# A change to a kernel

A Trainium2 kernel in raw Bass. Each change is traced through the code before it is run; then its result is given, and at the end why.

## The inputs

From the reference program:

~~~python
kernel_name = 'mk_conv_seq_d1_conv_nhwc192_e599f2'
_drawn_inputs = setup_inputs
def setup_inputs(seed: int = 0):
    np.random.seed(seed)
    _w = jnp.asarray
    def _rec_inputs():
        import jax
        import jax.numpy as jnp
        _gk = jax.random.key(seed)
        x = 7.572e-06 + 1 * jax.random.normal(jax.random.fold_in(_gk, 1), (16, 56, 56, 192), jnp.float32)
        return x
    x = _rec_inputs()
    def _L0_conv_setup():
        import jax, jax.numpy as jnp
        import numpy as np
        WS = 7
        SHIFT = 3
        NH = 6
        def layernorm(x, w, b, eps=1e-05):
            mu = jnp.mean(x, axis=-1, keepdims=True)
            var = jnp.var(x, axis=-1, keepdims=True)
            return (x - mu) * jax.lax.rsqrt(var + eps) * w + b
        key = jax.random.key(seed)
        ks = jax.random.split(key, 8)
        B, H, W, C = (16, 56, 56, 192)
        hid = 4 * C
        s = lambda k, shape, fan: jax.random.normal(k, shape, jnp.float32) * fan ** (-0.5)
        return {'x': jax.random.normal(ks[0], (B, H, W, C), jnp.float32), 'ln1_w': jnp.ones((C,), jnp.float32), 'ln1_b': jnp.zeros((C,), jnp.float32), 'qkv_w': s(ks[1], (C, 3 * C), C), 'qkv_b': jnp.zeros((3 * C,), jnp.float32), 'proj_w': s(ks[2], (C, C), C), 'proj_b': jnp.zeros((C,), jnp.float32), 'ln2_w': jnp.ones((C,), jnp.float32), 'ln2_b': jnp.zeros((C,), jnp.float32), 'mlp_w1': s(ks[3], (C, hid), C), 'mlp_b1': jnp.zeros((hid,), jnp.float32), 'mlp_w2': s(ks[4], (hid, C), hid), 'mlp_b2': jnp.zeros((C,), jnp.float32)}
    _L0_conv_all = _L0_conv_setup()
    _L0_conv_in = {k: v for k, v in _L0_conv_all.items() if k in ('ln1_w', 'ln1_b', 'qkv_w', 'qkv_b', 'proj_w', 'proj_b', 'ln2_w', 'ln2_b', 'mlp_w1', 'mlp_b1', 'mlp_w2', 'mlp_b2', )}
    del _L0_conv_all
    return {
        "x": x,
        "L0_conv_ln1_w": _L0_conv_in["ln1_w"],
        "L0_conv_ln1_b": _L0_conv_in["ln1_b"],
        "L0_conv_qkv_w": _L0_conv_in["qkv_w"],
        "L0_conv_qkv_b": _L0_conv_in["qkv_b"],
        "L0_conv_proj_w": _L0_conv_in["proj_w"],
        "L0_conv_proj_b": _L0_conv_in["proj_b"],
        "L0_conv_ln2_w": _L0_conv_in["ln2_w"],
        "L0_conv_ln2_b": _L0_conv_in["ln2_b"],
        "L0_conv_mlp_w1": _L0_conv_in["mlp_w1"],
        "L0_conv_mlp_b1": _L0_conv_in["mlp_b1"],
        "L0_conv_mlp_w2": _L0_conv_in["mlp_w2"],
        "L0_conv_mlp_b2": _L0_conv_in["mlp_b2"],
    }
def setup_inputs(seed=0):
    import zlib
    import numpy as np
    out = dict(_drawn_inputs(seed))
    spreads = {'L0_conv_ln1_w': (1.0, 0.2),
     'L0_conv_ln1_b': (0.0, 0.1),
     'L0_conv_qkv_b': (0.0, 0.1),
     'L0_conv_proj_b': (0.0, 0.1),
     'L0_conv_ln2_w': (1.0, 0.2),
     'L0_conv_ln2_b': (0.0, 0.1),
     'L0_conv_mlp_b1': (0.0, 0.1),
     'L0_conv_mlp_b2': (0.0, 0.1)}
    factors = {}
    for name, (base, spread) in spreads.items():
        noise = np.random.default_rng([zlib.crc32(name.encode()), seed]).standard_normal(out[name].shape)
        drawn = base * np.exp(spread * noise) if base else spread * noise
        out[name] = jnp.asarray(drawn.astype(out[name].dtype))
    for name, factor in factors.items():
        out[name] = (out[name] * factor).astype(out[name].dtype)
    return out
~~~

## The kernel

This version passes the check below. Parts that the changes do not touch are left out, as marked.

~~~python
from contextlib import ExitStack
import numpy as np
import concourse.bass as bass
from concourse import mybir
ALU = mybir.AluOpType
ACT = mybir.ActivationFunctionType
AX = mybir.AxisListType
F32 = mybir.dt.float32
F32R = mybir.dt.float32r
IMAGES, SIDE, C = 16, 56, 192
WS, SHIFT, HEADS = 7, 3, 6
HD = C // HEADS
TOK = WS * WS
ROWS_W = SIDE // WS
GROUPS = IMAGES * ROWS_W
WIN = ROWS_W
PAIRS = WIN // 2
EVEN = TOK + 1
N = WIN * EVEN
WIDE = 64
M = WIN * TOK
COLS = WIN * WIDE
HID = 4 * C
KC = HID // 128
A, B = 128, C - 128
# ... lines 26 to 32 stand in the diff
        def sb(name, shape, dt=F32):
            return ctx.enter_context(nc.sbuf_tensor(name, shape, dt))
        def sem(name):
            return ctx.enter_context(nc.semaphore(name))
        ident = sb("ident", [128, 128])
        raw = sb("raw", [128, 2, HID])
        wqkv = sb("wqkv", [128, 4, 3 * C], F32R)
        wproj = sb("wproj", [128, 4, C], F32R)
        w1 = sb("w1", [128, 4, HID], F32R)
        w2 = sb("w2", [128, KC, 4, 128], F32R)
        lnw = sb("lnw", [128, 2, 2])
# ... lines 44 to 61 stand in the diff
        qB = sb("qB", [64, N + WIDE - EVEN])
        kA = sb("kA", [128, WIN, 4, TOK])
        kB = sb("kB", [64, WIN, 2, TOK])
        vd = sb("vd", [128, PAIRS, 3, 2, 2, HD])
        prob = sb("prob", [128, PAIRS, HEADS, 64])
        mx = sb("mx", [128, PAIRS, HEADS])
# ... lines 68 to 88 stand in the diff
        V = 3
        S = (5, 2, 0, 1)
        T2 = 6
        H = (5, 2, 7, 6, 3, 4)
        Y = (5, 2)
        TY = (5, 2)
        T1 = 3
        TP = (0, 1, 7, 6)
        PV = (0, 1)
        PROJ = (3, 7)
# ... lines 99 to 107 left out
        zeroed = sem("zeroed")
# ... lines 109 to 112 left out
        bn2, mv2_done, ve2_done, rs2_done, z2_done = map(sem, ("bn2", "mv2_done", "ve2_done", "rs2_done", "z2_done"))
# ... lines 114 to 131 left out
        oh_ready = sem("oh_ready")
        ol_ready = sem("ol_ready")
        proj_done = sem("proj_done")
        x2_done = sem("x2_done")
# ... lines 136 to 139 left out
        y_done = sem("y_done")
        yT_ready = sem("yT_ready")
        ty_done = sem("ty_done")
        yo_done = sem("yo_done")
        def wait(eng, s, per_group, group, k):
# ... lines 145 to 167 stand in the diff
            with eng.Fori(0, (last - 2) // 2) as j:
                body(j * 2 + 3, 1)
                body(j * 2 + 4, 0)
            for i in range(last + 1, GROUPS + 1):
                body(i, i % 2)
        def attends(i):
            return not isinstance(i, int) or i < GROUPS
        def feeds(i):
            return not isinstance(i, int) or i > 0
        def more(i):
            return not isinstance(i, int) or i < GROUPS - 1
        def normalise(eng, i, half):
            wait(eng, p_rcp, 2, i, half + 1)
            for p in (2 * half, 2 * half + 1):
                eng.tensor_tensor(prob[:, p, :, 0:TOK], prob[:, p, :, 0:TOK],
                                  rcp[:, p, :].unsqueeze(2).broadcast_to([128, HEADS, TOK]), ALU.mult)\
                   .then_inc(p_norm[half], 1)
        def hidden_low(eng, prev, m):
            wait(eng, gh_ready, KC, prev, m + 1)
            wait(eng, y_done, 2, prev - 1, 2)
            own, n = (1, KC - GL_POOL) if m >= GL_POOL else (0, GL_POOL)
            eng.tensor_tensor(gl[:, m, :], g[:, m, :], gh[:, m, :].bitcast(F32), ALU.subtract).then_inc(gl_ready[own], 1)
# ... lines 190 to 194 left out
        QKV_ORDER = ((0, 128), (C, C + 128), (A, C), (C + A, 2 * C), (2 * C, 3 * C))
# ... lines 196 to 199 left out
        def _(sp):
            nload = 0
            def const(dst, src):
                nonlocal nload
                sp.dma_start(dst, src).then_inc(consts_loaded, 16)
                nload += 1
# ... lines 206 to 215 stand in the diff
                for lo, hi in segments:
                    cols = slice(at, at + hi - lo)
                    at += hi - lo
# ... lines 219 to 225 stand in the diff
                    const(dst[0:B, n, 1:2], column(src, A, B))
                    const(dst[B:128, n, 1:2], column(src, A, B))
            for t, lo, p0, n in ((0, 0, 0, 128), (1, C, 0, 128), (2, A, 0, 64), (2, C + A, 64, 64),
                                 (3, 2 * C, 0, 128), (4, 2 * C + A, 0, 64)):
                const(bias[p0:p0 + n, t:t + 1], column(qkv_b, lo, n))
            for k in range(KC):
                const(bias[:, 5 + k:6 + k], column(mlp_b1, 128 * k, 128))
            const(projb[:, :], row(proj_b))
            const(b2[:, 0:1], column(mlp_b2, 0, A))
            const(b2[0:B, 1:2], column(mlp_b2, A, B))
# ... lines 236 to 238 left out
            sp.wait_ge(w_lo, 1)
            sp.wait_ge(bias_mm, 1)
            load_raw(mlp_w1, ((0, HID),))
            load_x(0, 1, 1)
            sp.wait_ge(w_lo, 2)
            sp.wait_ge(bias_mm, 2)
            load_raw(proj_w, ((0, C),))
            sp.wait_ge(w_lo, 3)
            sp.dma_start(raw[:, :, :].rearrange("p a n -> p (a n)")[:, 0:KC * C]
                         .rearrange("p (k n) -> p k n", n=C),
                         mlp_w2.rearrange("(k p) n -> p k n", p=128)).then_inc(raw_loaded, 16)
            def body(i, parity):
                if not isinstance(i, int) or i < GROUPS - 2:
                    nxt = i + 2
                    wait(sp, z1_done, 1, i, 1)
                    wait(sp, xb_done, 1, i, 1)
                    load_x((nxt // ROWS_W), nxt % ROWS_W, parity)
# ... lines 256 to 263 stand in the diff
            sp.wait_ge(stored[1], 16 * MOVES * (GROUPS // 2))
# ... lines 265 to 271 stand in the diff
                pool.wait_ge(twice_ready, n + 1)
                pool.affine_select(out=twice[:, :], in_=twice[:, :], compare_op=ALU.not_equal, fill=1.0, base=-B * n,
                                   pattern=[[-1, B]], channel_multiplier=1).then_inc(twice_ready, 1)
            pool.wait_ge(ident_ready, 1)
            pool.affine_select(out=ident[:, :], in_=ident[:, :], compare_op=ALU.not_equal, fill=1.0, base=0,
# ... lines 277 to 285 stand in the diff
            pool.wait_ge(consts_loaded, 16 * NCONST)
            def add_proj_bias(grp, parity):
# ... lines 288 to 294 stand in the diff
                wait(pool, used, 1, grp - 1, 1)
                pool.tensor_tensor(ve[:, :], mv[:, :, 1], eps[:, :], ALU.add).then_inc(ve_done, 1)
                wait(pool, ve_done, 1, grp, 1)
                pool.tensor_tensor(rs[:, :], ve[:, :], mhalf[:, :], ALU.pow).then_inc(rs_done, 1)
            rstd(mv1, ve1, rs1, mv1_done, ve1_done, rs1_done, 0, z1_done)
            add_proj_bias(0, 0)
            rstd(mv1, ve1, rs1, mv1_done, ve1_done, rs1_done, 1, z1_done)
            def body(i, parity):
                prev = i - 1
                if feeds(i):
                    for m in range(GL_POOL):
                        hidden_low(pool, prev, m)
                if attends(i):
                    normalise(pool, i, 0)
                    rstd(mv2, ve2, rs2, mv2_done, ve2_done, rs2_done, i, z2_done)
                    if more(i + 1):
                        rstd(mv1, ve1, rs1, mv1_done, ve1_done, rs1_done, i + 2, z1_done)
                if more(i):
                    add_proj_bias(i + 1, 1 - parity)
            iterations(pool, body)
        @block.vector
        def _(dve):
            dve.wait_ge(pads_ready, 1)
            def norm_stats(src, st, mv, bn, mv_done, grp):
                for p in range(PAIRS):
                    last = dve.bn_stats(st[:, p, :], src[:, p, :])
                last.then_inc(bn, 1)
                wait(dve, bn, 1, grp, 1)
                dve.nop(nofuse=True)
                for p in range(PAIRS):
                    last = dve.bn_aggr(mv[:, p, :], st[:, p, :])
                last.then_inc(mv_done, 1)
            def norm_apply(src, mv, rs, z, grp, mv_done, rs_done, z_done):
                wait(dve, rs_done, 1, grp, 1)
                wait(dve, mv_done, 1, grp, 1)
                for p in range(PAIRS):
                    last = dve.tensor_scalar(z[:, p, :], src[:, p, :], mv[:, p, 0:1], rs[:, p:p + 1],
# ... lines 332 to 344 stand in the diff
                norm_stats(xin[:, parity, :, :], st1, mv1, bn1, mv1_done, grp)
            def apply1(grp, parity):
                wait(dve, t1_done, 1, grp - 1, 1)
                norm_apply(xin[:, parity, :, :], mv1, rs1, z1, grp, mv1_done, rs1_done, z1_done)
            dve.wait_ge(consts_loaded, 16 * NCONST)
            stats1(0, 0)
            apply1(0, 0)
            for stage, (w, cols, n) in enumerate(((wqkv, 3 * C, 0), (w1, HID, 1), (wproj, C, None))):
                dve.wait_ge(raw_loaded, 16 * sum(RAWS[:stage + 1]))
                if n is not None:
                    dve.wait_ge(bias_mm, stage + 1)
                    for part in range(2):
                        last = dve.tensor_scalar(raw[:, part, 0:cols], raw[:, part, 0:cols], lnw[:, n, part:part + 1],
                                                 None, ALU.mult)
                    last.then_inc(raw_scaled, 1)
                    dve.wait_ge(raw_scaled, stage + 1)
                for part in range(2):
                    last = dve.tensor_copy(w[:, 2 * part, :], raw[:, part, 0:cols])
                last.then_inc(w_hi, 1)
                dve.wait_ge(w_hi, stage + 1)
                for part in range(2):
                    last = dve.tensor_tensor(w[:, 2 * part + 1, :], raw[:, part, 0:cols],
                                             w[:, 2 * part, :].bitcast(F32), ALU.subtract)
                last.then_inc(w_lo, 1)
                if n == 0:
                    dve.tensor_tensor(biasf[:, 0:4], ps[:, 0, 0:4], bias[:, 0:4], ALU.add)
# ... lines 371 to 376 left out
            raw2 = raw[:, :, :].rearrange("p a n -> p (a n)")[:, 0:KC * C].rearrange("p (k n) -> p k n", n=C)
            dve.tensor_copy(w2[:, :, 0, :], raw2[:, :, 0:A])
            dve.tensor_copy(w2[:, :, 3, 0:B], raw2[:, :, A:C])
            dve.tensor_copy(w2[:, :, 2, 0:B], raw2[:, :, A:C]).then_inc(w_hi, 1)
            dve.wait_ge(w_hi, 4)
            dve.tensor_tensor(w2[:, :, 1, :], raw2[:, :, 0:A], w2[:, :, 0, :].bitcast(F32), ALU.subtract)
            dve.tensor_tensor(w2[:, :, 2, B:128], raw2[:, :, A:C], w2[:, :, 2, 0:B].bitcast(F32), ALU.subtract)\
               .then_inc(w_lo, 1)
            dve.wait_ge(bias_ready, 2)
            low_parts(T1, zh1, zl1, zh1_done, zl1_done, 0)
            stats1(1, 1)
            def scores(i, pairs):
                wait(dve, pt_done, PAIRS, i - 1, PAIRS)
                for p in pairs:
                    s = ps[:, S[p], 0:HEADS * TOK].rearrange("p (h k) -> p h k", k=TOK)
# ... lines 392 to 394 left out
                    dve.tensor_tensor(prob[:, p, :, 0:TOK], s,
                                      mx[:, p, :].unsqueeze(2).broadcast_to([128, HEADS, TOK]), ALU.subtract)\
                       .then_inc(s_sub, 1)
            def hidden(prev, m):
                wait(dve, g_done, KC, prev, m + 1)
                wait(dve, y_done, 2, prev - 1, 2)
# ... lines 401 to 407 stand in the diff
                    wait(dve, stored[parity], 16 * MOVES, prev // 2, 0)
                wait(dve, ty_done, 2, prev, half + 1)
                residual(half, TY[half], x2, yo[:, parity, :, :], yo_done)
            def row_sums(i, half):
                wait(dve, p_exp, 2, i, half + 1)
                pairs = slice(2 * half, 2 * half + 2)
                dve.tensor_reduce(psum_row[:, pairs, :], prob[:, pairs, :, 0:TOK], AX.X, ALU.add).then_inc(p_sum, 1)
                wait(dve, p_sum, 2, i, half + 1)
                dve.reciprocal(rcp[:, pairs, :], psum_row[:, pairs, :]).then_inc(p_rcp, 1)
            def body(i, parity):
                prev = i - 1
                if attends(i):
                    scores(i, (0, 1))
                if feeds(i):
                    low_parts(T2, zh2, zl2, zh2_done, zl2_done, prev)
                if attends(i):
                    scores(i, (2, 3))
                if more(i):
                    apply1(i + 1, 1 - parity)
                if feeds(i):
# ... lines 428 to 430 left out
                            hidden_low(dve, prev, m)
                if attends(i):
                    row_sums(i, 0)
                    row_sums(i, 1)
                    normalise(dve, i, 1)
                if more(i):
                    low_parts(T1, zh1, zl1, zh1_done, zl1_done, i + 1)
# ... lines 438 to 448 stand in the diff
                    result(prev, 1 - parity, 1)
                if attends(i):
                    wait(dve, xb_done, 1, i, 1)
                    wait(dve, yo_done, 2, i - 1, 2)
                    wait(dve, z2_done, 1, i - 1, 1)
                    for half in range(2):
                        wait(dve, proj_done, 2, i, half + 1)
                        residual(half, PROJ[half], xb, x2, x2_done)
                    wait(dve, x2_done, 2, i, 2)
                    norm_stats(x2, st2, mv2, bn2, mv2_done, i)
                    if more(i + 1):
                        stats1(i + 2, parity)
                    wait(dve, t2_done, 1, i - 1, 1)
                    norm_apply(x2, mv2, rs2, z2, i, mv2_done, rs2_done, z2_done)
            iterations(dve, body)
        @block.scalar
        def _(act):
            act.wait_ge(pads_ready, 1)
# ... lines 467 to 491 stand in the diff
            def values(i):
                wait(act, v_done, 1, i, 1)
                wait(act, pv_done, 2, i - 1, 2)
                vps = ps[:, V:V + 2, :].rearrange("p b (q n) -> p (b q) n", n=256)
                for w in range(2):
                    for par in range(2):
                        src = vps[64 * w:64 * w + 64, :, 0:C].rearrange("p q (j e d) -> p q j e d", j=3, e=2)
                        last = act.activation(vd[64 * par:64 * par + 64, :, :, w, par, :], src[:, :, :, par, :],
                                              ACT.Copy)
                last.then_inc(v_ready, 1)
            high_parts(T1, zh1, t1_done, zh1_done, 0)
            queries_and_keys(0)
            def body(i, parity):
                prev = i - 1
                if attends(i):
                    values(i)
                if feeds(i):
# ... lines 509 to 511 left out
                    act.activation(spare[:, :], ident[0:1, 0:1], ACT.Gelu).then_inc(spare_done, 1)
                    for m in range(KC):
                        wait(act, h_done, KC, prev, m + 1)
                        wait_hidden_low(act, prev - 1, m)
                        act.activation(g[:, m, :], ps[:, H[m], 0:M], ACT.Gelu, bias=biasf[:, 5 + m:6 + m])\
                           .then_inc(g_done, 1)
                if attends(i):
                    for half in range(2):
                        pairs = slice(2 * half, 2 * half + 2)
                        wait(act, s_sub, PAIRS, i, 2 * half + 2)
                        act.activation(prob[:, pairs, :, 0:TOK], prob[:, pairs, :, 0:TOK], ACT.Exp, scale=SCALE)\
                           .then_inc(p_exp, 1)
                if attends(i):
                    wait(act, pv_done, 2, i - 1, 2)
                    for p in range(PAIRS):
                        wait(act, pt_done, PAIRS, i, p + 1)
                        act.activation(pt[:, p, :, :, :],
                                       ps[:, TP[p], 0:384].rearrange("p (j w q) -> p j w q", j=3, w=2)[:, :, :, 0:TOK],
                                       ACT.Copy).then_inc(pt_ready, 1)
                if more(i):
                    wait(act, v_done, 1, i, 1)
                    high_parts(T1, zh1, t1_done, zh1_done, i + 1)
                if feeds(i):
# ... lines 535 to 549 stand in the diff
            iterations(act, body)
        @block.tensor
        def _(pe):
            pe.wait_ge(pads_ready, 1)
            pe.wait_ge(ident_ready, 2)
            pe.wait_ge(twice_ready, 3)
            pe.wait_ge(consts_loaded, 16 * NCONST)
# ... lines 557 to 564 stand in the diff
                    pe.matmul(ps[0:m, bank, col:col + 1], raw[:, 0, c0:c0 + m], lnb[:, n, 0:1], start=True, stop=False)
                    last = pe.matmul(ps[0:m, bank, col:col + 1], raw[0:64, 1, c0:c0 + m], lnb[0:64, n, 1:2],
                                     start=False, stop=True)
                last.then_inc(bias_mm, 1)
# ... lines 569 to 571 left out
            transposes(T1, z1, t1_done)
            pe.wait_ge(raw_loaded, 16 * (RAWS[0] + RAWS[1]))
# ... lines 574 to 590 stand in the diff
                wait(pe, zl1_done, 2, i, 2)
                wait(pe, ol_ready, 4, i - 1, 4)
                for t in (1, 0, 2):
                    project(ps[:, QK[t], 0:N], zh1, zl1, wqkv, lambda w, part: w[:, part, 128 * t:128 * t + 128])\
                        .then_inc(qk_done, 1)
            def v(i):
# ... lines 597 to 603 stand in the diff
                    if pairs[0] == 0:
                        wait(pe, qk_ready, 2, i, 1 if lo == 0 else 2)
                        if lo:
                            pe.nop(nofuse=True)
                    for p in pairs:
                        if lo == 0 and p < 2:
                            wait(pe, yo_done, 2, i - 2, p + 1)
                        for w in range(2):
                            c0, r = (2 * p + w) * EVEN, slice(64 * w, 64 * w + 64)
                            last = pe.matmul(ps[r, S[p], lo * TOK:(lo + n) * TOK], q[:, c0:c0 + WIDE],
                                             k[:, 2 * p + w, :, :].rearrange("p h k -> p (h k)"), start=True, stop=True)
                        if lo:
                            last.then_inc(s_done, 1)
            def mlp1(prev):
                def chunk(m, passes, waits={}):
                    return project(ps[:, H[m], 0:M], zh2, zl2, w1, lambda w, part: w[:, part, 128 * m:128 * m + 128],
                                   passes=passes, waits=waits)
                wait(pe, zh2_done, 2, prev, 1)
                for m in range(2):
                    if attends(prev + 1):
# ... lines 624 to 629 left out
                for m in range(2, KC):
                    if m == 4 and attends(prev + 1):
                        wait(pe, v_ready, 1, prev + 1, 1)
                    chunk(m, range(5)).then_inc(h_done, 1)
            def mlp2_high(prev):
                for part, halves in ((0, (0, 1)), (1, (2,))):
                    wait(pe, g_done, KC, prev, part + 1)
                    for k in range(KC):
                        wait(pe, gh_ready, KC, prev, k + 1)
                        for half in halves:
                            pe.matmul(ps[:, Y[part], 0:M], w2[:, k, half, :], gh[:, k, :],
                                      start=(k == 0 and half == halves[0]), stop=False)
            def mlp2_low(prev, part):
                for k in range(KC):
                    wait_hidden_low(pe, prev, k)
                    last = pe.matmul(ps[:, Y[part], 0:M], w2[:, k, 3 * part, :], gl[:, k, :], start=False,
                                     stop=(k == KC - 1))
                last.then_inc(y_done, 1)
            def turn_result(prev):
# ... lines 649 to 656 stand in the diff
            def turn_probs(i):
                for p in range(PAIRS):
# ... lines 659 to 661 left out
                    for j in range(3):
                        last = pe.transpose(ps[:, TP[p], 128 * j:128 * j + 128],
                                            prob[:, p, 2 * j:2 * j + 2, :].rearrange("p h k -> p (h k)"), ident[:, :])
                    last.then_inc(pt_done, 1)
            def pv(i):
                wait(pe, v_ready, 1, i, 1)
                for p in range(PAIRS):
                    wait(pe, pt_ready, PAIRS, i, p + 1)
# ... lines 670 to 677 stand in the diff
                        last.then_inc(pv_done, 1)
            def proj(i):
                if more(i):
                    wait(pe, zl1_done, 2, i + 1, 2)
                for p in range(PAIRS):
# ... lines 683 to 690 stand in the diff
            def body(i, parity):
                prev = i - 1
                if attends(i):
                    v(i)
                    s(i, (0, 1))
                if feeds(i):
                    wait(pe, z2_done, 1, prev, 1)
                    wait(pe, x2_done, 2, prev, 2)
                    if attends(i):
                        wait(pe, qk_ready, 2, i, 2)
                    transposes(T2, z2, t2_done)
                if attends(i):
                    s(i, (2, 3))
                if feeds(i):
# ... lines 705 to 707 left out
                if more(i):
                    wait(pe, z1_done, 1, i + 1, 1)
                    if feeds(i):
                        wait(pe, g_done, KC, prev, KC)
                    else:
                        wait(pe, v_ready, 1, i, 1)
                    transposes(T1, z1, t1_done)
                if attends(i):
                    turn_probs(i)
                if feeds(i):
                    mlp2_low(prev, 1)
                if attends(i):
                    pv(i)
                if feeds(i):
                    turn_result(prev)
                if attends(i):
                    proj(i)
                if more(i):
                    qk(i + 1)
            iterations(pe, body)
_INS = ["x"] + ["L0_conv_" + n for n in ("ln1_w", "ln1_b", "qkv_w", "qkv_b", "proj_w", "proj_b", "ln2_w", "ln2_b",
                                         "mlp_w1", "mlp_b1", "mlp_w2", "mlp_b2")]
def kernel(**inputs):
# ... lines 731 to 738 left out
    out = nc.dram_tensor("out", (IMAGES, SIDE, SIDE, C), F32, kind="ExternalOutput").ap()
# ... lines 740 to 742 left out
~~~

## The check

Each version is built for the chip and then run in the instruction-level simulator with its race detector on. The run must end, and the outputs must be finite and agree with the reference within bounds. A version can fail by a data race, a semaphore race, a deadlock, NaN or inf, wrong values, a read of memory that it has not written, or a refusal by the build. The simulator fills memory that was never written with NaN and refuses most reads of bytes that still belong to an earlier tile. The race detector takes semaphore waits and drains, with what follows from them, as order. Queue order serves between TensorE's matmuls and transposes, except in the row-tile case below; on another engine it does not order a compute instruction's write after an earlier compute instruction's read, whatever the distance. It also counts as data races, when nothing orders them, two engines on one PSUM bank and 32-partition quadrant, reads included; two matmuls from different row tiles of one tiling mode into one bank and quadrant; and two Pool instructions in which different Q7 cores both read or both write the same 16 partitions, the cores being counted from each operand's start partition. A wait on an engine's compute instruction covers its earlier compute instructions. Most reads of SBUF or PSUM bytes last written under another tensor's name are refused, padding included.

## Change 1, to the kernel above

~~~diff
--- before.py
+++ after.py
@@ -26,7 +26,8 @@
 SCALE = float(HD) ** -0.5
 EPS = 1e-5
 GL_POOL = 4
-MOVES = 2 * (WIN + 1)
+PART = M // PAIRS
+MOVES = 5
 def swin_kernel(nc, x, ln1_w, ln1_b, qkv_w, qkv_b, proj_w, proj_b, ln2_w, ln2_b, mlp_w1, mlp_b1, mlp_w2,
                 mlp_b2, out):
     with ExitStack() as ctx:
@@ -44,18 +45,18 @@
         lnb = sb("lnb", [128, 2, 2])
         bias = sb("bias", [128, 5 + KC])
         biasf = sb("biasf", [128, 5 + KC])
-        projb = sb("projb", [128, C])
+        projb = sb("projb", [PART, C])
         b2 = sb("b2", [128, 2])
         twice = sb("twice", [128, B])
-        mhalf = sb("mhalf", [128, PAIRS])
-        eps = sb("eps", [128, PAIRS])
-        xin = sb("xin", [128, 2, PAIRS, C])
-        xb = sb("xb", [128, PAIRS, C])
-        st1 = sb("st1", [128, PAIRS, 6])
-        mv1 = sb("mv1", [128, PAIRS, 2])
-        ve1 = sb("ve1", [128, PAIRS])
-        rs1 = sb("rs1", [128, PAIRS])
-        z1 = sb("z1", [128, PAIRS, C])
+        mhalf = sb("mhalf", [PART, PAIRS])
+        eps = sb("eps", [PART, PAIRS])
+        xin = sb("xin", [PART, 2, PAIRS, C])
+        xb = sb("xb", [PART, PAIRS, C])
+        st1 = sb("st1", [PART, PAIRS, 6])
+        mv1 = sb("mv1", [PART, PAIRS, 2])
+        ve1 = sb("ve1", [PART, PAIRS])
+        rs1 = sb("rs1", [PART, PAIRS])
+        z1 = sb("z1", [PART, PAIRS, C])
         zh1 = sb("zh1", [128, 2, COLS], F32R)
         zl1 = sb("zl1", [128, COLS], F32R)
         qA = sb("qA", [128, N + WIDE - EVEN])
@@ -68,21 +69,21 @@
         psum_row = sb("psum_row", [128, PAIRS, HEADS])
         rcp = sb("rcp", [128, PAIRS, HEADS])
         pt = sb("pt", [128, PAIRS, 3, 2, TOK])
-        oh = sb("oh", [128, 2, COLS], F32R)
-        ol = sb("ol", [128, COLS], F32R)
-        x2 = sb("x2", [128, PAIRS, C])
-        st2 = sb("st2", [128, PAIRS, 6])
-        mv2 = sb("mv2", [128, PAIRS, 2])
-        ve2 = sb("ve2", [128, PAIRS])
-        rs2 = sb("rs2", [128, PAIRS])
-        z2 = sb("z2", [128, PAIRS, C])
+        oh = sb("oh", [128, 2, M], F32R)
+        ol = sb("ol", [128, M], F32R)
+        x2 = sb("x2", [PART, PAIRS, C])
+        st2 = sb("st2", [PART, PAIRS, 6])
+        mv2 = sb("mv2", [PART, PAIRS, 2])
+        ve2 = sb("ve2", [PART, PAIRS])
+        rs2 = sb("rs2", [PART, PAIRS])
+        z2 = sb("z2", [PART, PAIRS, C])
         zh2 = sb("zh2", [128, 2, M], F32R)
         zl2 = sb("zl2", [128, M], F32R)
         g = sb("g", [128, KC, M])
         gh = sb("gh", [128, KC, M], F32R)
         gl = sb("gl", [128, KC, M], F32R)
-        yT = sb("yT", [128, 2, COLS])
-        yo = sb("yo", [128, 2, PAIRS, C])
+        yT = sb("yT", [128, 2, M])
+        yo = sb("yo", [PART, 2, PAIRS, C])
         spare = sb("spare", [1, 1])
         ps = ctx.enter_context(nc.psum_tensor("ps", [128, 8, 512], F32))
         QK = (0, 1, 6)
@@ -145,23 +146,35 @@
             v = group * per_group + k
             if not isinstance(v, int) or v > 0:
                 eng.wait_ge(s, v)
-        def pair_of(buf, pair):
-            return buf[:, 2 * WIDE * pair:2 * WIDE * (pair + 1)]
-        def windows(cols, n=EVEN, stride=WIDE):
+        def span(p):
+            return slice(PART * p, PART * (p + 1))
+        def windows(cols, stride=WIDE, n=EVEN):
             return cols.rearrange("p (w t) -> p w t", t=stride)[:, :, 0:n]
-        def of_half(cols, half):
-            return windows(cols, TOK)[:, WIN // 2 * half:WIN // 2 * (half + 1), :]
+        def in_windows(cols, stride):
+            return cols.rearrange("p (w t) -> p w t", t=stride)[:, :, 0:TOK]\
+                       .rearrange("p w (r c) -> p w r c", c=WS)
+        def in_rows(cols):
+            return cols.rearrange("p (r w c) -> p w r c", r=WS, w=WIN)
+        def views(bank):
+            if bank == T1:
+                return in_rows, lambda cols: in_windows(cols, WIDE)
+            return lambda cols: cols, lambda cols: cols
+        def half_rows(cols, half):
+            return cols.rearrange("p (r c) -> p r c", r=WS)[:, :, SIDE // 2 * half:SIDE // 2 * (half + 1)]
         def outputs(half, part):
-            return windows(ps[:, PV[half], part * N // 2:(part + 1) * N // 2], TOK, EVEN)
+            return ps[:, PV[half], part * M // 2:(part + 1) * M // 2].rearrange("p (r c) -> p r c", r=WS)
         def moves(image_rows, win_row):
             top = (image_rows * SIDE + win_row * WS + SHIFT) * SIDE
             low = (image_rows * SIDE + ((win_row + 1) % ROWS_W) * WS) * SIDE
-            for w in range(WIN):
-                at = 64 * (w % 2)
-                for c0, nc_ in (((WS * w + SHIFT, WS),) if w < WIN - 1 else ((WS * w + SHIFT, WS - SHIFT), (0, SHIFT))):
-                    for r0, nr in ((top, WS - SHIFT), (low, SHIFT)):
-                        yield at, nr * nc_, w // 2, (r0 + c0) * C, [[SIDE * C, nr], [C, nc_], [1, C]]
-                        at += nr * nc_
+            turn = (WS - SHIFT) * SIDE - SHIFT
+            for lo, hi, src in ((0, turn, top + SHIFT), (turn, M - SHIFT, low), (M - SHIFT, M, top)):
+                while lo < hi:
+                    blk, at = divmod(lo, PART)
+                    whole = 0 if at else (hi - lo) // PART
+                    n, blocks = (PART, whole) if whole else (min(hi - lo, PART - at), 1)
+                    yield at, n, slice(blk, blk + blocks), src * C, [[C, n], [PART * C, blocks], [1, C]]
+                    lo += n * blocks
+                    src = src + n * blocks
         def iterations(eng, body, last=GROUPS - 4):
             for i in range(3):
                 body(i, i % 2)
@@ -206,10 +219,10 @@
             def column(v, lo, n):
                 return bass.AP(v.tensor, v.offset + lo, [[1, n], [1, 1]])
             def row(v):
-                return bass.AP(v.tensor, v.offset, [[0, 128], [1, C]])
+                return bass.AP(v.tensor, v.offset, [[0, PART], [1, C]])
             def load_x(g_row, win_row, parity):
-                for p0, np_, pair, off, ap in moves(g_row, win_row):
-                    sp.dma_start(xin[p0:p0 + np_, parity, pair, :], bass.AP(x.tensor, off, ap))\
+                for p0, np_, blocks, off, ap in moves(g_row, win_row):
+                    sp.dma_start(xin[p0:p0 + np_, parity, blocks, :], bass.AP(x.tensor, off, ap))\
                       .then_inc(x_loaded[parity], 16)
             def load_raw(w, segments):
                 at = 0
@@ -219,7 +232,7 @@
                     sp.dma_start(raw[:, 0, cols], w[0:A, lo:hi]).then_inc(raw_loaded, 16)
                     sp.dma_start(raw[0:B, 1, cols], w[A:C, lo:hi]).then_inc(raw_loaded, 16)
                     sp.dma_start(raw[B:128, 1, cols], w[A:C, lo:hi]).then_inc(raw_loaded, 16)
-            sp.wait_ge(zeroed, 2)
+            sp.wait_ge(zeroed, 1)
             for n, (w, b) in enumerate(((ln1_w, ln1_b), (ln2_w, ln2_b))):
                 for src, dst in ((w, lnw), (b, lnb)):
                     const(dst[:, n, 0:1], column(src, 0, A))
@@ -256,8 +269,8 @@
                 if feeds(i):
                     prev = i - 1
                     wait(sp, yo_done, 2, prev, 2)
-                    for p0, np_, pair, off, ap in moves(prev // ROWS_W, prev % ROWS_W):
-                        sp.dma_start(bass.AP(out.tensor, off, ap), yo[p0:p0 + np_, 1 - parity, pair, :])\
+                    for p0, np_, blocks, off, ap in moves(prev // ROWS_W, prev % ROWS_W):
+                        sp.dma_start(bass.AP(out.tensor, off, ap), yo[p0:p0 + np_, 1 - parity, blocks, :])\
                           .then_inc(stored[1 - parity], 16)
             iterations(sp, body)
             sp.wait_ge(stored[0], 16 * MOVES * (GROUPS // 2))
@@ -265,7 +278,6 @@
         @block.gpsimd
         def _(pool):
             pool.memset(b2[:, :], 0.0).then_inc(zeroed, 1)
-            pool.memset(xin[:, :, :, :], 0.0).then_inc(zeroed, 1)
             pool.memset(twice[:, :], 0.0).then_inc(twice_ready, 1)
             pool.memset(ident[:, :], 0.0).then_inc(ident_ready, 1)
             for n in range(2):
@@ -277,9 +289,9 @@
                                pattern=[[-1, 128]], channel_multiplier=1).then_inc(ident_ready, 1)
             pool.memset(mhalf[:, :], -0.5)
             pool.memset(eps[:, :], EPS)
-            for t in (kA, kB, vd, prob, x2, z1, z2, yT):
+            for t in (kA, kB, vd, prob):
                 pool.memset(t[:], 0.0)
-            for t in (zh1, oh, zl1, ol, w2, qA, qB):
+            for t in (zh1, zl1, w2, qA, qB):
                 last = pool.memset(t[:] if t is qA or t is qB else t[:].bitcast(F32), 0.0)
             last.then_inc(pads_ready, 1)
             pool.wait_ge(pads_ready, 1)
@@ -288,7 +300,7 @@
                 wait(pool, x_loaded[parity], 16 * MOVES, grp // 2, 16 * MOVES)
                 wait(pool, x2_done, 2, grp - 1, 2)
                 pool.tensor_tensor(xb[:, :, :], xin[:, parity, :, :],
-                                   projb[:, :].unsqueeze(1).broadcast_to([128, PAIRS, C]), ALU.add)\
+                                   projb[:, :].unsqueeze(1).broadcast_to([PART, PAIRS, C]), ALU.add)\
                     .then_inc(xb_done, 1)
             def rstd(mv, ve, rs, mv_done, ve_done, rs_done, grp, used):
                 wait(pool, mv_done, 1, grp, 1)
@@ -332,13 +344,13 @@
                                              ALU.subtract, ALU.mult)
                 last.then_inc(z_done, 1)
             def low_parts(bank, zh, zl, hi_done, lo_done, grp):
-                stride, n = (WIDE, EVEN) if zh is zh1 else (TOK, TOK)
+                take, put = views(bank)
                 wait(dve, hi_done, 2, grp, 1)
-                dve.tensor_tensor(windows(zl[:, :], n, stride), windows(ps[:, bank, :], n),
-                                  windows(zh[:, 0, :], n, stride).bitcast(F32), ALU.subtract).then_inc(lo_done, 1)
+                dve.tensor_tensor(put(zl[:, :]), take(ps[:, bank, 0:M]), put(zh[:, 0, :]).bitcast(F32), ALU.subtract)\
+                   .then_inc(lo_done, 1)
                 wait(dve, hi_done, 2, grp, 2)
-                dve.tensor_tensor(windows(zh[0:64, 1, :], n, stride), windows(ps[64:128, bank + 1, :], n),
-                                  windows(zh[64:128, 1, :], n, stride).bitcast(F32), ALU.subtract).then_inc(lo_done, 1)
+                dve.tensor_tensor(put(zh[0:64, 1, :]), take(ps[64:128, bank + 1, 0:M]),
+                                  put(zh[64:128, 1, :]).bitcast(F32), ALU.subtract).then_inc(lo_done, 1)
             def stats1(grp, parity):
                 wait(dve, x_loaded[parity], 16 * MOVES, grp // 2, 16 * MOVES)
                 wait(dve, z1_done, 1, grp - 1, 1)
@@ -401,7 +413,7 @@
                 dve.tensor_copy(gh[:, m, :], g[:, m, :]).then_inc(gh_ready, 1)
             def residual(half, bank, src, dst, add_done):
                 dve.tensor_tensor(dst[:, 2 * half:2 * half + 2, :],
-                                  ps[:, bank, :].rearrange("p (q n) -> p q n", n=256)[:, :, 0:C],
+                                  ps[0:PART, bank, :].rearrange("p (q n) -> p q n", n=256)[:, :, 0:C],
                                   src[:, 2 * half:2 * half + 2, :], ALU.add).then_inc(add_done, 1)
             def result(prev, parity, half):
                 if half == 0:
@@ -438,11 +450,11 @@
                 if attends(i):
                     for half in range(2):
                         wait(dve, oh_ready, 4, i, 2 * half + 2)
-                        dve.scalar_tensor_tensor(of_half(ol[:, :], half), outputs(half, 0), biasf[:, 3:4],
-                                                 of_half(oh[:, 0, :], half).bitcast(F32), ALU.add, ALU.subtract)\
+                        dve.scalar_tensor_tensor(half_rows(ol[:, :], half), outputs(half, 0), biasf[:, 3:4],
+                                                 half_rows(oh[:, 0, :], half).bitcast(F32), ALU.add, ALU.subtract)\
                            .then_inc(ol_ready, 1)
-                        dve.scalar_tensor_tensor(of_half(oh[64:128, 1, :], half), outputs(half, 1)[0:64],
-                                                 biasf[0:64, 4:5], of_half(oh[0:64, 1, :], half).bitcast(F32),
+                        dve.scalar_tensor_tensor(half_rows(oh[64:128, 1, :], half), outputs(half, 1)[0:64],
+                                                 biasf[0:64, 4:5], half_rows(oh[0:64, 1, :], half).bitcast(F32),
                                                  ALU.add, ALU.subtract).then_inc(ol_ready, 1)
                 if feeds(i):
                     result(prev, 1 - parity, 0)
@@ -467,25 +479,23 @@
             act.wait_ge(bias_ready, 2)
             act.wait_ge(ident_ready, 2)
             def high_parts(bank, zh, t_done, hi_done, grp):
-                stride, n = (WIDE, EVEN) if zh is zh1 else (TOK, TOK)
+                take, put = views(bank)
                 wait(act, t_done, 1, grp, 1)
-                act.activation(windows(zh[:, 0, :], n, stride), windows(ps[:, bank, :], n), ACT.Copy)\
-                   .then_inc(hi_done, 1)
-                act.activation(windows(zh[64:128, 1, :], n, stride), windows(ps[64:128, bank + 1, :], n), ACT.Copy)\
-                   .then_inc(hi_done, 1)
+                act.activation(put(zh[:, 0, :]), take(ps[:, bank, 0:M]), ACT.Copy).then_inc(hi_done, 1)
+                act.activation(put(zh[64:128, 1, :]), take(ps[64:128, bank + 1, 0:M]), ACT.Copy).then_inc(hi_done, 1)
             def queries_and_keys(grp):
                 wait(act, s_done, PAIRS, grp - 1, PAIRS)
                 wait(act, qk_done, 3, grp, 1)
                 for h in range(4):
                     r = slice(32 * h, 32 * h + 32)
-                    act.activation(kA[r, :, h, :], windows(ps[r, QK[1], 0:N], TOK, EVEN), ACT.Identity,
+                    act.activation(kA[r, :, h, :], windows(ps[r, QK[1], 0:N], EVEN, TOK), ACT.Identity,
                                    bias=biasf[r, 1:2])
                 wait(act, qk_done, 3, grp, 2)
                 act.activation(qA[:, 0:N], ps[:, QK[0], 0:N], ACT.Identity, bias=biasf[:, 0:1]).then_inc(qk_ready, 1)
                 wait(act, qk_done, 3, grp, 3)
                 for h in range(2):
                     r, s = slice(32 * h, 32 * h + 32), slice(64 + 32 * h, 96 + 32 * h)
-                    act.activation(kB[r, :, h, :], windows(ps[s, QK[2], 0:N], TOK, EVEN), ACT.Identity,
+                    act.activation(kB[r, :, h, :], windows(ps[s, QK[2], 0:N], EVEN, TOK), ACT.Identity,
                                    bias=biasf[s, 2:3])
                 act.activation(qB[:, 0:N], ps[0:64, QK[2], 0:N], ACT.Identity, bias=biasf[0:64, 2:3])\
                    .then_inc(qk_ready, 1)
@@ -535,15 +545,15 @@
                     for part in range(2):
                         wait(act, y_done, 2, prev, part + 1)
                         wait(act, ty_done, 2, prev - 1, 2)
-                        act.activation(windows(yT[:, part, :], TOK), windows(ps[:, Y[part], 0:M], TOK, TOK),
-                                       ACT.Identity, bias=b2[:, part:part + 1]).then_inc(yT_ready, 1)
+                        act.activation(yT[:, part, :], ps[:, Y[part], 0:M], ACT.Identity,
+                                       bias=b2[:, part:part + 1]).then_inc(yT_ready, 1)
                 if attends(i):
                     wait(act, proj_done, 2, i - 1, 2)
                     for half in range(2):
                         wait(act, pv_done, 2, i, half + 1)
-                        act.activation(of_half(oh[:, 0, :], half), outputs(half, 0), ACT.Identity, bias=biasf[:, 3:4])\
+                        act.activation(half_rows(oh[:, 0, :], half), outputs(half, 0), ACT.Identity, bias=biasf[:, 3:4])\
                            .then_inc(oh_ready, 1)
-                        act.activation(of_half(oh[0:64, 1, :], half), outputs(half, 1)[0:64], ACT.Identity,
+                        act.activation(half_rows(oh[0:64, 1, :], half), outputs(half, 1)[0:64], ACT.Identity,
                                        bias=biasf[0:64, 4:5]).then_inc(oh_ready, 1)
                 if more(i):
                     queries_and_keys(i + 1)
@@ -557,8 +567,8 @@
             def transposes(bank, z, t_done):
                 for p in range(PAIRS):
                     for part in range(2):
-                        last = pe.transpose(ps[:, bank + part, 128 * p:128 * p + 128],
-                                            z[:, p, 64 * part:64 * part + 128], ident[:, :])
+                        last = pe.transpose(ps[:, bank + part, PART * p:PART * (p + 1)],
+                                            z[:, p, 64 * part:64 * part + 128], ident[0:PART, 0:PART])
                 last.then_inc(t_done, 1)
             def offsets(bank, n, tiles):
                 for col, (c0, m) in enumerate(tiles):
@@ -574,17 +584,17 @@
             offsets(1, 1, [(128 * k, 128) for k in range(KC)])
             pe.wait_ge(w_lo, 4)
             pe.wait_ge(bias_ready, 2)
-            def project(dst, zh, zl, w, cols, pair=None, passes=range(5), waits={}):
+            def project(dst, zh, zl, w, cols, tokens=None, passes=range(5), waits={}):
                 operands = ((zh[:, 0, :], 0), (zh[:, 0, :], 1), (zl[:, :], 0), (zh[:, 1, :], 2), (zh[:, 1, :], 3))
                 for n in passes:
                     act_, part = operands[n]
                     for s, per_group, group, k in waits.get(n, ()):
                         wait(pe, s, per_group, group, k)
-                    if pair is None:
+                    if tokens is None:
                         last = pe.matmul(dst, cols(w, part), act_ if zh is zh2 else windows(act_), start=(n == 0),
                                          stop=(n == 4))
                     else:
-                        last = pe.matmul(dst, pair_of(act_, pair), cols(w, part), start=(n == 0), stop=(n == 4))
+                        last = pe.matmul(dst, act_[:, tokens], cols(w, part), start=(n == 0), stop=(n == 4))
                 return last
             def qk(i):
                 wait(pe, zh1_done, 2, i, 2)
@@ -597,7 +607,7 @@
                 wait(pe, x2_done, 2, i - 1, 1)
                 for p in range(PAIRS):
                     last = project(ps[:, V + p // 2, 256 * (p % 2):256 * (p % 2) + C], zh1, zl1, wqkv,
-                                   lambda w, part: w[:, part, 2 * C:3 * C], pair=p)
+                                   lambda w, part: w[:, part, 2 * C:3 * C], tokens=slice(2 * WIDE * p, 2 * WIDE * (p + 1)))
                 last.then_inc(v_done, 1)
             def s(i, pairs):
                 for lo, n, q, k in ((0, 4, qA, kA), (4, 2, qB, kB)):
@@ -649,8 +659,8 @@
                 wait(pe, yT_ready, 2, prev, 2)
                 for p in range(PAIRS):
                     bank, c0 = TY[p // 2], 256 * (p % 2)
-                    pe.transpose(ps[:, bank, c0:c0 + A], pair_of(yT[:, 0, :], p), ident[:, :])
-                    last = pe.matmul(ps[:, bank, c0 + A:c0 + C], pair_of(yT[:, 1, :], p), twice[:, :], start=True,
+                    pe.transpose(ps[0:PART, bank, c0:c0 + A], yT[:, 0, span(p)], ident[:, :])
+                    last = pe.matmul(ps[0:PART, bank, c0 + A:c0 + C], yT[:, 1, span(p)], twice[:, :], start=True,
                                      stop=True)
                     if p % 2:
                         last.then_inc(ty_done, 1)
@@ -670,8 +680,8 @@
                     for w in range(2):
                         for j in range(3):
                             r = slice(64 * (j % 2), 64 * (j % 2) + 64)
-                            c0 = (j // 2) * N // 2 + (2 * (p % 2) + w) * EVEN
-                            last = pe.matmul(ps[r, PV[p // 2], c0:c0 + TOK],
+                            c0 = (2 * (p % 2) + w) * WS
+                            last = pe.matmul(outputs(p // 2, j // 2)[r, :, c0:c0 + WS],
                                              vd[:, p, j, w, :, :].rearrange("p e d -> p (e d)"),
                                              pt[:, p, j, w, :], start=True, stop=True)
                     if p % 2:
@@ -683,8 +693,9 @@
                     a, b = 2 * (p // 2) + 1, 2 * (p // 2) + 2
                     parts = {0: [(oh_ready, 4, i, a)], 2: [(ol_ready, 4, i, a)],
                              3: [(oh_ready, 4, i, b), (ol_ready, 4, i, b)]}
-                    last = project(ps[:, PROJ[p // 2], 256 * (p % 2):256 * (p % 2) + C], oh, ol, wproj,
-                                   lambda w, part: w[:, part, :], pair=p, waits={} if p % 2 else parts)
+                    last = project(ps[0:PART, PROJ[p // 2], 256 * (p % 2):256 * (p % 2) + C], oh, ol, wproj,
+                                   lambda w, part: w[:, part, :], tokens=span(p),
+                                   waits={} if p % 2 else parts)
                     if p % 2:
                         last.then_inc(proj_done, 1)
             qk(0)
~~~

### Trace

**Step 1, hunks in order.**
- Constants: `PART = M // PAIRS` = 392 // 4 = 98; `MOVES` goes from 18 to 5.
- Token buffers (`xin`, `xb`, `z1`, `x2`, `z2`, `yo`, the statistics, `projb`) go to 98 partitions.
- `oh`, `ol` and `yT` shrink from 512 columns to M = 392.
- Helpers: `span`, `in_windows`, `in_rows`, `views`, `half_rows`, a new `outputs`, a new `moves`.
- `row`, `load_x` and the store use 98 partitions and block slices.
- SP waits `zeroed` at 1; the Pool memsets of `xin`, `x2`, `z1`, `z2`, `yT`, `oh`, `ol` go.
- `low_parts`/`high_parts` (banks 3, 4 and 6, 7) use `views`; `residual` reads 98 partitions.
- The `oh`/`ol` writes use `half_rows`; the `yT` write is flat.
- `transposes`, `turn_result`, `pv` and `proj` use 98-token blocks or row-ordered columns.

**Step 2, `moves`.** Does it yield five transfers?
- `turn` = 4·56 − 3 = 221.
- Segment 0..221: `at` = 0 and `whole` = 2 give 98×2; then block 2, 25 rows.
- Segment 221..389: block 2 from row 25, 73 rows; block 3 from row 0, 95 rows.
- Segment 389..392: block 3 from row 95, 3 rows.

That is five transfers and 98·2 + 25 + 73 + 95 + 3 = 392 tokens, so 80 increments per group matches `16 * MOVES`.

**Step 3, which tokens land where.** Token 53 (row 0, column 53) takes flat offset 56, which is column 0 of the next row. It belongs to window 7 either way. Tokens 389..391 take columns 0..2 of the top row, again window 7. Only the order inside window 7 changes, and no printed line adds a position-dependent mask or bias. The store uses the same map. For `win_row` 7, `low` is image row 0 and the top segment ends at row 55, column 55, in bounds.

**Step 4, removed memsets.** `xin` is wholly written by the five loads. `z1`, `z2` and `x2` are written over all 98 partitions before use. `yT` is written over all 392 columns, and `turn_result` waits `wait(pe, yT_ready, 2, prev, 2)`. `b2` still has its memset, ordered by `zeroed` 1. The pads of `zh1` and `zl1` keep their memset. `oh` and `ol` now have no writer before ACT and DVE write them, so their readers need exact waits (step 8).

**Step 5, transposes and views.** `transposes` takes [98, 128] with `ident[0:PART, 0:PART]` and writes [128, 98] at columns 98p, ending at 392, inside one bank. The T1 views pair the row-ordered 392 columns with the 8 windows of pitch 64; each must name row, window and column in the same order for the copy to be right. T2 is flat on both sides. Both sides of each view hold 392 elements, within the 64-column window pitch.

**Step 6, `pv`.** For p = 0, w = 0: `c0` = 0, columns 0..6 of each 28-wide row. For p = 1, w = 1: `c0` = 21, columns 21..27. Part 1 starts at column 196, and the total 392 fits the bank. Each matmul has `start=True, stop=True`; nothing accumulates across the cleared bits. Half 0 (bank 0) therefore holds windows 0..3, half 1 (bank 1) windows 4..7, both in row order.

**Step 7, writing `oh`.** `half_rows(oh[:, 0, :], half)` covers, in each of seven rows, columns 28·half to 28·half + 27. Half 0 writes tokens 0..27, 56..83, 112..139 and so on. Half 1 writes 28..55, 84..111 and so on. ACT's increments of `oh_ready` for group i run 4i+1 and 4i+2 (half 0), then 4i+3 and 4i+4 (half 1). DVE's `ol_ready` runs the same way.

**Step 8, reading `oh`.** `proj` reads `tokens=span(p)`. For p = 0 that is tokens 0..97, which is row 0 whole and 42 columns of row 1. Tokens 28..55 and 84..97 belong to half 1. The waits are `a, b = 2 * (p // 2) + 1, 2 * (p // 2) + 2`. For p = 0 this is a = 1, b = 2: pass 0 waits `oh_ready` at 4i+1, pass 2 `ol_ready` at 4i+1, pass 3 both at 4i+2.

Half 1's first write signals 4i+3. Before the change, `pair_of` for p = 0 and 1 read windows 0..3, which were exactly half 0, so those numbers were enough. Does another wait cover it?
- `wait(pe, zl1_done, 2, i + 1, 2)` is for DVE's `low_parts(T1, ...)`, issued before the `ol` instructions.
- `pt_ready` and `v_ready` belong to earlier ACT instructions.
- `pv_done` is PE's own signal, on which ACT waits; it orders PE before ACT.

None covers the half 1 write. The p = 1 block (tokens 98..195) has `waits={}`, so it inherits only p = 0's. From p = 2 on, pass 3 reaches 4i+4, after the first two blocks have been read.

**Step 9, first trip.** At i = 0, PE passes `oh_ready` ≥ 1 after one ACT instruction and reads `oh[:, 0, 0:98]`. ACT must still run the half 0 part 1 copy, then half 1. The PE read and ACT's write of tokens 28..55 have no order in either direction. The same holds for DVE's half 1 write of `ol` and for `oh[64:128, 1, :]`. With the memset gone, an early read in group 0 also meets unwritten NaN bytes; in later groups it meets the previous group's values.

**Step 10, the rest.** `turn_result` writes 98 partitions, and `residual` reads `ps[0:PART, ...]`. `proj_done` still guards the rewrite of `oh`. The store waits for both `yo_done` halves. These close.

**Step 11, weighing.** The unordered PE read against ACT's and DVE's half 1 writes is present in every group and on every schedule. Unwritten bytes in group 0 are its companion and could surface as a never-written read or NaN instead. The forecast is failure, reported as a data race on `oh`/`ol`.

Verdict before the run: it fails with a data race (chance of passing: 4 in 100).

### Result

The version read memory that it had not written, or went out of bounds.

~~~text
RuntimeError: Attempt to read data for sbuf tensor oh (id: 40) accessed memory that's partially uninitialized
~~~

## Trying a fix

Steps 8 and 9 found it: the message's `oh`, id 40, is what `proj` reads through `tokens=span(p)` while half 1 is unwritten in group 0. Both halves must be counted before each operand's first pass: 3 for `oh[:, 0, :]` and `ol`, 4 for the second parts.

~~~diff
--- before.py
+++ after.py
@@ -691,5 +691,5 @@
                     wait(pe, zl1_done, 2, i + 1, 2)
                 for p in range(PAIRS):
-                    a, b = 2 * (p // 2) + 1, 2 * (p // 2) + 2
+                    a, b = 3, 4
                     parts = {0: [(oh_ready, 4, i, a)], 2: [(ol_ready, 4, i, a)],
                              3: [(oh_ready, 4, i, b), (ol_ready, 4, i, b)]}
~~~

Counts 3 and 4 cover both halves of each operand before its first read, for `oh` and for `ol`. ACT and DVE reach them after `pv` and need nothing from `proj`, so no cycle of waits forms. The increment after count 3 is ordered after those already counted. What remains is a value fault in the new row-ordered views, or a race in a left-out line, which the early stop hid; both look small. Chance of passing: 87 in 100.

The patched version passed the check.

The pass confirms that counts 3 and 4 in `proj` close the early read, for `oh` and for `ol`; the patched version was not run on a chip. It cures the fault and keeps the change. It gives up starting `proj` before ACT's half 1 write, which a 98-token block needs anyway; waits before the loop would serve too. The forecast's "need nothing from `proj`" is too wide: ACT's `wait(act, proj_done, 2, i - 1, 2)` needs the previous group's.

## Why change 1 failed

The check's rule decides the case: an ordinary matmul's read of never-written memory is refused, and semaphore waits and drains, with what follows from them, must order the read after every producer whose bytes it touches. In the passing original, `pair_of` for p = 0 and 1 read exactly windows 0..3, half 0, so the same counts sufficed. A chip would be harmed: the Trainium skill's architecture overview says engines run in parallel, ordered only by semaphores, so PE could multiply unwritten data or the previous group's.

The trace in hindsight. Step 11 went wrong in its last sentence: "The forecast is failure, reported as a data race". It ranked the race report before the refused read, which its sentence before had rightly named as possible. Step 4 had already noted that `oh` has no writer before ACT and DVE, so in group 0 an early `proj` can read unwritten columns before the conflicting write exists. "On every schedule" fits the missing order, not which report comes first.

Step 5 left the order of the T1 views as a condition, "each must name row, window and column in the same order", and did not work it out. The patched version leaves those views alone and its outputs agree with the reference, so no second fault of wrong values lay behind the first. The race and the unwritten read share the same too-low wait counts, which the patched version raises.

To carry over. When a buffer's column order changes, recompute which producer halves each consumer slice spans and compare that with its wait counts. If the same change removes the buffer's memset, a too-early first read may be refused as unwritten before any race is reported.
